# Output projection on the tensor engine at the end of the attention layer: wait distances and loop shape for two alternating PSUM buffers

A Trainium2 kernel in raw Bass, reviewed for correctness before it was run.

## The reference

~~~python
import numpy as np
import jax
import jax.numpy as jnp
def _softmax(x, axis=-1):
    return jax.nn.softmax(x, axis=axis)
def _gelu(x):
    return jax.nn.gelu(x, approximate=True)
def _silu(x):
    return jax.nn.silu(x)
def _sigmoid(x):
    return jax.nn.sigmoid(x)
def _layernorm(x, axis=-1, eps=1e-05):
    m = jnp.mean(x, axis=axis, keepdims=True)
    v = jnp.var(x, axis=axis, keepdims=True)
    return (x - m) / jnp.sqrt(v + eps)
def _scatter_add(tgt, idx, src, axis=0):
    return tgt.at[idx].add(src)
def _segment_sum(src, seg, n):
    return jax.ops.segment_sum(src, seg, n)
kernel_name = 'mk_gnn_preln_d2_gnn_r8_4da9fe'
def setup_inputs(seed: int=0):
    np.random.seed(seed)
    _w = jnp.asarray
    def _rec_inputs():
        import jax
        import jax.numpy as jnp
        _gk = jax.random.key(seed)
        x = -0.0003713 + 1 * jax.random.normal(jax.random.fold_in(_gk, 1), (6250, 128), jnp.float32)
        _s = jax.random.randint(jax.random.fold_in(_gk, 2), (100000,), 0, 6250, jnp.int32)
        _d = jax.random.randint(jax.random.fold_in(_gk, 3), (100000,), 0, 6250, jnp.int32)
        _loop = jnp.arange(6250, dtype=jnp.int32)
        src = jnp.concatenate([_s, _d, _loop])
        dst = jnp.concatenate([_d, _s, _loop])
        _o = jnp.argsort(dst, stable=True)
        src = src[_o]
        dst = dst[_o]
        edge_attr_128 = -6.47781e-05 + 0.999943 * jax.random.normal(jax.random.fold_in(_gk, 12), (206250, 128), jnp.float32)
        return (x, src, dst, edge_attr_128)
    x, src, dst, edge_attr_128 = _rec_inputs()
    def _L0_gnn_setup():
        import jax, jax.numpy as jnp
        import numpy as np
        N_NODES = 12500
        N_EDGES = 200000
        N_NODE_F = 128
        N_EDGE_F = 128
        N_GLOBAL_F = 64
        N_GRAPHS = 256
        HIDDEN = 128
        IN_DIM = N_NODE_F + N_EDGE_F + N_GLOBAL_F
        key = jax.random.key(seed)
        k1, k2, k3, k4, k5, k6 = jax.random.split(key, 6)
        node_feats = jax.random.normal(k1, (N_NODES, N_NODE_F), dtype=jnp.float32)
        edge_feats = jax.random.normal(k2, (N_EDGES, N_EDGE_F), dtype=jnp.float32)
        global_feats = jax.random.normal(k3, (N_GRAPHS, N_GLOBAL_F), dtype=jnp.float32)
        W = jax.random.normal(k4, (HIDDEN, IN_DIM), dtype=jnp.float32) * (1.0 / np.sqrt(IN_DIM))
        edge_index = jax.random.randint(k5, (2, N_EDGES), 0, N_NODES, dtype=jnp.int64)
        batch = jnp.sort(jax.random.randint(k6, (N_NODES,), 0, N_GRAPHS, dtype=jnp.int64))
        return {'node_feats': node_feats, 'edge_feats': edge_feats, 'global_feats': global_feats, 'W': W, 'edge_index': edge_index, 'batch': batch}
    _L0_gnn_all = _L0_gnn_setup()
    _L0_gnn_in = {k: v for k, v in _L0_gnn_all.items() if k in ('global_feats', 'W')}
    del _L0_gnn_all
    def _L1_gnn_setup():
        import jax, jax.numpy as jnp
        import numpy as np
        N_NODES = 12500
        N_EDGES = 75000
        DIM = 128
        key = jax.random.key(seed)
        ks = jax.random.split(key, 7)
        scale = 1.0 / np.sqrt(DIM)
        h = jax.random.normal(ks[0], (N_NODES, DIM), dtype=jnp.float32)
        edges = jax.random.randint(ks[1], (2, N_EDGES), 0, N_NODES, dtype=jnp.int32)
        Wq = jax.random.normal(ks[2], (DIM, DIM), dtype=jnp.float32) * scale
        Wk = jax.random.normal(ks[3], (DIM, DIM), dtype=jnp.float32) * scale
        Wv = jax.random.normal(ks[4], (DIM, DIM), dtype=jnp.float32) * scale
        Wp = jax.random.normal(ks[5], (DIM, DIM), dtype=jnp.float32) * scale
        bp = jnp.zeros((DIM,), dtype=jnp.float32)
        return {'h': h, 'edges': edges, 'Wq': Wq, 'Wk': Wk, 'Wv': Wv, 'Wp': Wp, 'bp': bp}
    _L1_gnn_all = _L1_gnn_setup()
    _L1_gnn_in = {k: v for k, v in _L1_gnn_all.items() if k in ('Wq', 'Wk', 'Wv', 'Wp', 'bp')}
    del _L1_gnn_all
    return {'x': x, 'src': src, 'dst': dst, 'edge_attr_128': edge_attr_128, 'L0_gnn_global_feats': _L0_gnn_in['global_feats'], 'L0_gnn_W': _L0_gnn_in['W'], 'L1_gnn_Wq': _L1_gnn_in['Wq'], 'L1_gnn_Wk': _L1_gnn_in['Wk'], 'L1_gnn_Wv': _L1_gnn_in['Wv'], 'L1_gnn_Wp': _L1_gnn_in['Wp'], 'L1_gnn_bp': _L1_gnn_in['bp']}
def reference(x, src, dst, edge_attr_128, L0_gnn_global_feats, L0_gnn_W, L1_gnn_Wq, L1_gnn_Wk, L1_gnn_Wv, L1_gnn_Wp, L1_gnn_bp):
    import jax
    import jax.numpy as jnp
    def _L0_gnn_ref(node_feats, edge_feats, global_feats, W, edge_index, batch):
        import jax, jax.numpy as jnp
        import numpy as np
        N_NODES = 12500
        N_EDGES = 200000
        N_NODE_F = 128
        N_EDGE_F = 128
        N_GLOBAL_F = 64
        N_GRAPHS = 256
        HIDDEN = 128
        IN_DIM = N_NODE_F + N_EDGE_F + N_GLOBAL_F
        n_nodes = node_feats.shape[0]
        idx_dst = edge_index[1]
        sums = jax.ops.segment_sum(edge_feats, idx_dst, num_segments=n_nodes)
        counts = jax.ops.segment_sum(jnp.ones((edge_feats.shape[0],), dtype=edge_feats.dtype), idx_dst, num_segments=n_nodes)
        mean_edge = sums / jnp.maximum(counts, 1.0)[:, None]
        out = jnp.concatenate([node_feats, mean_edge, global_feats[batch]], axis=1)
        h = jnp.einsum('ni,oi->no', out, W)
        return jax.nn.softplus(h) - jnp.log(jnp.asarray(2.0, dtype=h.dtype))
    def _L1_gnn_ref(h, edges, Wq, Wk, Wv, Wp, bp):
        import jax, jax.numpy as jnp
        import numpy as np
        N_NODES = 12500
        N_EDGES = 75000
        DIM = 128
        src, dst = (edges[0], edges[1])
        N, d = h.shape
        q = h @ Wq.T
        k = h @ Wk.T
        v = h @ Wv.T
        scores = jnp.sum(q[dst] * k[src], axis=1) / jnp.sqrt(jnp.asarray(d, h.dtype))
        max_per_dst = jax.ops.segment_max(scores, dst, num_segments=N)
        exp = jnp.exp(jnp.clip(scores - max_per_dst[dst], -50.0, 50.0))
        sum_per_dst = jax.ops.segment_sum(exp, dst, num_segments=N)
        alpha = exp / (sum_per_dst[dst] + 1e-09)
        alpha = jnp.nan_to_num(alpha, nan=0.0, posinf=0.0, neginf=0.0)
        agg = jax.ops.segment_sum(v[src] * alpha[:, None], dst, num_segments=N)
        return jax.nn.relu(agg @ Wp.T + bp + h)
    edge_index = jnp.stack([src, dst])
    batch0 = jnp.zeros((6250,), jnp.int32)
    h = jnp.maximum(_layernorm(x, axis=-1), 0.0)
    x = x + _L0_gnn_ref(h, edge_attr_128, L0_gnn_global_feats, L0_gnn_W, edge_index, batch0)
    h = jnp.maximum(_layernorm(x, axis=-1), 0.0)
    x = x + _L1_gnn_ref(h, edge_index, L1_gnn_Wq, L1_gnn_Wk, L1_gnn_Wv, L1_gnn_Wp, L1_gnn_bp)
    return x
_drawn_inputs = setup_inputs
def setup_inputs(seed=0):
    import zlib
    import numpy as np
    out = dict(_drawn_inputs(seed))
    spreads = {'L1_gnn_bp': (0.0, 0.1)}
    factors = {}
    for name, (base, spread) in spreads.items():
        noise = np.random.default_rng([zlib.crc32(name.encode()), seed]).standard_normal(out[name].shape)
        drawn = base * np.exp(spread * noise) if base else spread * noise
        out[name] = jnp.asarray(drawn.astype(out[name].dtype))
    for name, factor in factors.items():
        out[name] = (out[name] * factor).astype(out[name].dtype)
    return out
~~~

## The kernel before

This version passed the check below.

Parts that the change does not touch are left out, as marked.

~~~python
from contextlib import ExitStack
import concourse.bass as bass
from concourse import mybir
F32 = mybir.dt.float32
BF16 = mybir.dt.bfloat16
I32 = mybir.dt.int32
ALU = mybir.AluOpType
ACT = mybir.ActivationFunctionType
AX = mybir.AxisListType
P = 128
J = 13
GROUP = P * J
W = 60
WS = 64
NT = 125
CT = 5
RING = 4
BIG = 1.0e30
CLIP = 1.9287498479639178e-22
LN_EPS = 1e-5
LN_STEPS = 9
LN2 = 0.6931471805599453
def build(nc, x, src, dst, edge_attr, global_feats, W0, Wq, Wk, Wv, Wp, bp, out):
    N, D = x.shape
    E = src.shape[0]
    GF = global_feats.shape[1]
    assert D == P and N % (NT * CT) == 0
    G = -(-E // GROUP)
    LAST = E - GROUP
    REPEATED = (G - 1) * GROUP - LAST
    assert G % RING == 0 and G % 2 == 0 and 0 <= REPEATED < GROUP and G <= P
    TILES = N // NT
    CHUNKS = TILES // CT
    CN = CT * NT
    NW = -(-N // W)
    FIRST = 512
    NPAD = N + W
    SCALE = float(D) ** -0.5
    x_t = x.rearrange("(t p) d -> p t d", p=NT)
    out_t = out.rearrange("(t p) d -> p t d", p=NT)
    def group_edges(g):
        return edge_attr[bass.ds(g * GROUP, GROUP), :].rearrange("(p j) d -> p j d", j=J)
    def group_sources(g):
        return src[bass.ds(g * GROUP, GROUP)].rearrange("(p j) -> p j", j=J)
    with ExitStack() as ctx:
        def sb(name, shape, dt=F32):
            return ctx.enter_context(nc.sbuf_tensor(name, shape, dt))
        def ps(name, shape, dt=F32):
            return ctx.enter_context(nc.psum_tensor(name, shape, dt))
        def sem(name):
            return ctx.enter_context(nc.semaphore(name))
        h_table = nc.dram_tensor("h_table", [N, D], F32, kind="Internal").ap()
        h_table_t = h_table.rearrange("(t p) d -> p t d", p=NT)
        ident = sb("ident", [P, P])
        ones = sb("ones", [P, P])
# ... lines 56 to 61 left out
        Wqk = sb("Wqk", [P, P])
        Wvp = sb("Wvp", [P, P])
        g0 = sb("g0", [GF, 1])
        global_part = sb("global_part", [P, 1])
        bp_rep = sb("bp_rep", [NT, P])
        dst_f = sb("dst_f", [P, G * J])
        dst_w = sb("dst_w", [P, G * J])
# ... lines 69 to 79 left out
        X = sb("X", [NT, TILES, D])
# ... lines 81 to 84 left out
        QK = sb("QK", [P, NPAD])
# ... lines 86 to 109 left out
        def ln_tiles(name, n):
            return [sb(f"{name}_stats", [NT, n, 6])] + \
                [sb(f"{name}_{what}", [NT, n]) for what in ("mean2", "diff", "var", "rstd", "shift")]
        ln1 = ln_tiles("ln1", TILES)
        ln2 = ln_tiles("ln2", CT)
        var, rstd, shift = ln1[3:]
        var2, rstd2, shift2 = ln2[3:]
        def chunk_buffer(slot, half, parts=P):
            return rows[0:parts, slot].rearrange("p j d -> p (j d)")[:, half * 6 * D:half * 6 * D + CT * D]\
                .rearrange("p (t d) -> p t d", d=D)
        def flat(chunk):
            return chunk.rearrange("p t d -> p (t d)")[:, 0:CN]
        def by_tile(flat_chunk):
            return flat_chunk.rearrange("p (t n) -> p t n", n=NT)
        h1 = chunk_buffer(0, 0, NT)
        h1T = flat(chunk_buffer(0, 1))
        softp = flat(chunk_buffer(1, 0))
        positive = flat(chunk_buffer(1, 1))
        h2 = chunk_buffer(2, 0, NT)
        h2T = flat(chunk_buffer(2, 1))
        aggT = [flat(chunk_buffer(0, 0)), flat(chunk_buffer(0, 1))]
        h_in = [chunk_buffer(1, 0, NT), chunk_buffer(1, 1, NT)]
        y = [chunk_buffer(2, 0, NT), chunk_buffer(2, 1, NT)]
        pA = ps("pA", [P, 2, 512])
        pB = ps("pB", [P, 2, 512])
        pC = ps("pC", [P, 2, 512])
        pD = ps("pD", [P, 2, 512])
        def two_banks(t):
            return t[:, :, :].rearrange("p b n -> p (b n)")
        def node_tiles(t, width=P):
            return two_banks(t)[:, 0:CT * P].rearrange("p (t d) -> p t d", d=P)[:, :, 0:width]
        scores_ps = [two_banks(t)[:, 0:J * WS].rearrange("p (j n) -> p j n", n=WS)[:, :, 0:W] for t in (pB, pC)]
        turned_ps = pD[:, 0, 0:P]
        spread_ps = pD[:, 0, P:P + W]
# ... lines 144 to 221 left out
        agg_turn = sem("agg_turn")
        aggT_ready = sem("aggT_ready")
        bias_added = sem("bias_added")
        h_in_loaded = [sem(f"h_in_loaded{i}") for i in range(2)]
        out_mm = sem("out_mm")
        y_step = sem("y_step")
        y_ready = sem("y_ready")
        out_stored = [sem(f"out_stored{i}") for i in range(2)]
        GATHER = 16 * J
        WIDE = G
# ... lines 232 to 244 left out
        def _(sp):
# ... lines 246 to 249 left out
            for tile, source in ((W0_sb, W0), (Wq_sb, Wq), (Wk_sb, Wk), (Wv_sb, Wv), (Wp_sb, Wp)):
                sp.dma_start(tile[:, :], source).then_inc(weights_loaded, 16)
            sp.dma_start(bp_rep[:, :], bp.unsqueeze(0).to_broadcast([NT, P])).then_inc(weights_loaded, 16)
            sp.dma_start(g0[:, :], global_feats[0:1, :].rearrange("a f -> f a")).then_inc(weights_loaded, 16)
            sp.dma_start(X[:, :, :], x_t).then_inc(x_loaded, 16)
# ... lines 255 to 268 left out
            with sp.If(wide > 0):
                with sp.Fori(0, G - 1) as g:
                    load_edges(group_edges(g), 0, WIDE + g * NW)
                load_edges(last_edges, 0, WIDE + (G - 1) * NW)
            with sp.Fori(0, CHUNKS) as c:
                sp.wait_ge(h2_ready, c + 1)
                sp.dma_start(h_table_t[:, bass.ds(c * CT, CT), :], h2).then_inc(h2_stored, 16)
            def load_sources(source, slot, engine_done):
                for s, value in engine_done:
# ... lines 278 to 292 left out
            def load_h(c, slot):
                sp.dma_start(h_in[slot], h_table_t[:, bass.ds(c * CT, CT), :]).then_inc(h_in_loaded[slot], 16)
            def store_y(c, slot):
                sp.wait_ge(y_ready, c + 1)
                sp.dma_start(out_t[:, bass.ds(c * CT, CT), :], y[slot]).then_inc(out_stored[slot], 16)
            sp.wait_ge(sum_inverted, 1)
            load_h(0, 0)
            load_h(1, 1)
            with sp.Fori(0, CHUNKS // 2 - 1) as k:
                for i in range(2):
                    store_y(k * 2 + i, i)
                    load_h(k * 2 + i + 2, i)
            for i in range(2):
                store_y(CHUNKS - 2 + i, i)
            for i in range(2):
                sp.wait_ge(out_stored[i], 16 * (CHUNKS // 2))
        @block.gpsimd
        def _(pool):
# ... lines 311 to 314 left out
            pool.iota(window_iota[:, :], pattern=[[1, W]], base=0, channel_multiplier=0,
                      allow_small_or_imprecise_dtypes=True).then_inc(const_made, 1)
            pool.wait_ge(const_made, 5)
            pool.affine_select(out=ident[:, :], in_=ident[:, :], compare_op=ALU.not_equal, fill=1.0, base=0,
# ... lines 319 to 338 left out
            with pool.If(wide > 0):
                with pool.Fori(0, G) as g:
                    split_lowest(0, g + G, g * NW + WIDE)
            with pool.Fori(0, CHUNKS) as c:
                pool.wait_ge(inverse_ready, c + 1)
                pool.sem_inc(mean_turn, 1)
                a = acc[:, bass.ds(c * CN, CN)]
                pool.tensor_tensor(a, a, norm[:, bass.ds(c * CN, CN)], ALU.mult).then_inc(mean_ready, 1)
            pool.wait_ge(update_ready, CHUNKS)
            pool.memset(sums_norms[:, :, :], 0.0).then_inc(cleared, 1)
            last_row = pool.to_reg(N - 1)
            def gather(slot, loads, free):
# ... lines 351 to 353 left out
                for j in range(J):
                    pool.indirect_dma_start(
                        out=rows[:, slot, j, :], out_offset=None, in_=h_table,
                        in_offset=bass.IndirectOffsetOnAxis(ap=srcs[:, slot, j:j + 1], axis=0),
                        bounds_check=last_row).then_inc(gathered[slot], 16)
            pool.wait_ge(h2_stored, 16 * CHUNKS)
            pool.wait_ge(qk_ready, CHUNKS)
            pool.wait_ge(x1_ready, CHUNKS)
            for g in range(RING):
                gather(g, 16, 0)
# ... lines 364 to 369 left out
            def divide(slot, c, loads):
                pool.wait_ge(sum_inverted, c + 1)
                wait_if(pool, out_mm, c - 1)
                pool.sem_inc(agg_turn, 1)
                pool.tensor_tensor(aggT[slot], acc[:, bass.ds(c * CN, CN)], norm[:, bass.ds(c * CN, CN)],
                                   ALU.mult).then_inc(aggT_ready, 1)
                pool.wait_ge(h_in_loaded[slot], loads)
                pool.tensor_tensor(h_in[slot], h_in[slot], bp_rep[:, :].unsqueeze(1).to_broadcast([NT, CT, P]),
                                   ALU.add).then_inc(bias_added, 1)
            for i in range(2):
                divide(i, i, 16)
            with pool.Fori(1, CHUNKS // 2) as k:
                for i in range(2):
                    divide(i, k * 2 + i, (k + 1) * 16)
        @block.tensor
        def _(pe):
            pe.wait_ge(const_made, 6)
            pe.wait_ge(weights_loaded, 16 * 7)
            pe.transpose(pA[:, 0, 0:P], W0_sb[:, 0:D], ident[:, :])
            pe.transpose(pA[:, 0, P:2 * P], W0_sb[:, D:2 * D], ident[:, :])
            pe.transpose(pA[0:GF, 0, 2 * P:3 * P], W0_sb[:, 2 * D:2 * D + GF], ident[:, :])
            pe.transpose(pA[:, 0, 3 * P:4 * P], Wp_sb[:, :], ident[:, :]).then_inc(weight_turned, 1)
            pe.matmul(pA[:, 1, 0:P], Wq_sb[:, :], Wk_sb[:, :], start=True, stop=True).then_inc(weight_turned, 1)
            pe.wait_ge(weight_copied, 4)
            pe.matmul(pB[:, 0, 0:P], Wv_sb[:, :], WpT[:, :], start=True, stop=True)
            pe.matmul(pB[:, 0, P:P + 1], WgT[:, :], g0[:, :], start=True, stop=True).then_inc(weight_turned, 1)
            pe.wait_ge(prep, 3)
            pe.transpose(pD[0:G, 0, 0:P], low_p[:, :], ident[:, :])
            pe.transpose(pD[0:G, 0, P:2 * P], high_p[:, :], ident[:, :]).then_inc(bounds_turned, 1)
            pe.wait_ge(prep, 6)
            pe.matmul(pD[:, 1, 0:G], ones[0:G, :], low_diag[:, :], start=True, stop=True).then_inc(bounds_turned, 1)
            pe.transpose(pD[0:1, 1, P:P + G], high[:, :], ident[0:G, 0:G]).then_inc(bounds_turned, 1)
            def sums(slot, edge_slot, loads, n, m, lag):
                pe.wait_ge(edges_loaded[edge_slot], loads)
                pe.wait_ge(onehot_ready, n + 1)
                wait_if(pe, sums_added, n - lag + 1)
                hot = onehot16[slot]
                for j in range(J):
                    pe.matmul(pA[:, slot, W:2 * W], ones16[:, :], hot[:, j, :], start=(j == 0), stop=(j == J - 1))
                for j in range(J):
                    pe.matmul(pA[:, slot, 0:W], upper(rows[:, edge_slot])[:, j, :], hot[:, j, :],
                              start=(j == 0), stop=False)
                pe.wait_ge(residue_ready, m + 1)
                for j in range(J):
                    pe.matmul(pA[:, slot, 0:W], upper(residue[slot])[:, j, :], hot[:, j, :], start=False, stop=False)
                pe.wait_ge(lowest_ready, m + 1)
                for j in range(J):
                    mm = pe.matmul(pA[:, slot, 0:W], lowest[slot][:, j, :], hot[:, j, :],
                                   start=False, stop=(j == J - 1))
                mm.then_inc(sums_ready, 1)
            pe.wait_ge(weight_copied, 7)
            for g in range(RING):
                sums(g % 2, g, 16, g, g, 2)
            with pe.Fori(1, G // RING) as k:
                for i in range(RING):
                    sums(i % 2, i, (k + 1) * 16, k * RING + i, k * RING + i, 2)
            pe.wait_ge(base_ready, 1)
            wide = load_wide(pe)
            with pe.If(wide > 0):
                with pe.Fori(0, G) as g:
                    with pe.Fori(0, NW) as w:
                        sums(0, 0, (g + G // RING + 1) * 16, g * NW + w + WIDE, g + G, 1)
            def turn_h1(c):
                pe.wait_ge(h1_ready, c + 1)
                wait_if(pe, x1_ready, c - 1)
                for t in range(CT):
                    mm = pe.transpose(node_tiles(pA, NT)[:, t, :], h1[:, t, :], ident[0:NT, 0:NT])
                mm.then_inc(h1_turned, 1)
            def project(c):
                pe.wait_ge(h1T_ready, c + 1)
                pe.wait_ge(mean_ready, c + 1)
                wait_if(pe, positive_ready, c)
                for bank, first, n in ((0, 0, FIRST), (1, FIRST, CN - FIRST)):
                    pe.matmul(pB[:, bank, 0:n], WnT[:, :], h1T[:, first:first + n], start=True, stop=False)
                    mm = pe.matmul(pB[:, bank, 0:n], WeT[:, :], acc[:, bass.ds(c * CN + first, n)],
                                   start=False, stop=True)
                mm.then_inc(update_ready, 1)
            def turn_update(c, copied):
                pe.wait_ge(softp_summed, c + 1)
                pe.wait_ge(h1T_ready, copied)
                for t in range(CT):
                    mm = pe.transpose(node_tiles(pA)[0:NT, t, :], by_tile(softp)[:, t, :], ident[:, :])
                mm.then_inc(softp_turned, 1)
            def query(c):
                pe.wait_ge(h2_ready, c + 1)
                wait_if(pe, h2T_ready, c)
                for t in range(CT):
                    mm = pe.transpose(node_tiles(pC, NT)[:, t, :], h2[:, t, :], ident[0:NT, 0:NT])
                mm.then_inc(h2_turned, 1)
                pe.wait_ge(h2T_ready, c + 1)
                wait_if(pe, qk_stored, c)
                pe.matmul(pD[:, 0, 0:FIRST], Wqk[:, :], h2T[:, 0:FIRST], start=True, stop=True)
                pe.matmul(pD[:, 1, 0:CN - FIRST], Wqk[:, :], h2T[:, FIRST:CN],
                          start=True, stop=True).then_inc(qk_ready, 1)
            def update_chunk(c, first, last):
                project(c)
                if not last:
                    turn_h1(c + 1)
                if not first:
                    query(c - 1)
                turn_update(c, c + 1 if last else c + 2)
            pe.wait_ge(sums_added, G)
            turn_h1(0)
            update_chunk(0, True, False)
            with pe.Fori(1, CHUNKS - 1) as c:
                update_chunk(c, False, False)
            update_chunk(CHUNKS - 1, False, True)
            query(CHUNKS - 1)
            pe.wait_ge(qk_stored, CHUNKS)
            pe.wait_ge(qk_padded, 1)
            TURNS = [range(0, 4), range(4, 7), range(7, 10), range(10, 13)]
            def turn_rows(rows_slot, gathers, m, turns):
                if turns[0] == 0:
                    pe.wait_ge(gathered[rows_slot], gathers)
                for q in turns:
                    wait_if(pe, rowsT_ready, m * 4 + q - 1)
                    for a, j in enumerate(TURNS[q]):
                        mm = pe.transpose(pA[:, q % 2, a * P:(a + 1) * P], rows[:, rows_slot, j, :], ident[:, :])
                    mm.then_inc(rows_turned, 1)
            def scores(slot, base, n, m, lag):
                pe.wait_ge(rowsT_ready, m * 4 + 4)
                wait_if(pe, masked_ready, n - lag + 1)
                for j in range(J):
                    mm = pe.matmul(scores_ps[slot][:, j, :], rowsT[:, j, :], QK[:, bass.ds(base, W)],
                                   start=True, stop=True)
                mm.then_inc(scores_ready, 1)
            def turn_top(n):
                pe.wait_ge(tile_top_ready, n + 1)
                wait_if(pe, new_top_ready, n)
                pe.transpose(turned_ps, tile_top[:, :], ident[:, :]).then_inc(top_turned, 1)
            def spread_top(n):
                pe.wait_ge(const_made, 6)
                pe.wait_ge(group_top_ready, n + 1)
                pe.transpose(spread_ps, group_top[:, :].to_broadcast([W, P]), ident[0:W, 0:W]) \
                    .then_inc(top_spread, 1)
            def aggregate(rows_slot, n, tiles):
                if tiles[0] == 0:
                    pe.wait_ge(probs_ready, n + 1)
                    wait_if(pe, agg_added, n)
                for j in tiles:
                    pe.matmul(agg_ps, rows[:, rows_slot, j, :], probs[:, j, :],
                              start=(j == 0), stop=(j == J - 1))
                if tiles[-1] == J - 1:
                    pe.wait_ge(prob_sum_ready, n + 1)
                    pe.matmul(sum_ps, ones[:, :], prob_sum[:, :], start=True, stop=True).then_inc(agg_ready, 1)
            ALL, EARLY, LATE = range(J), range(0, 6), range(6, J)
            def edge_step(i, g, next_gathers, first=False, last=False):
                scores(i % 2, load_base(pe, g), g, g, 2)
                if not last:
                    turn_rows((i + 1) % RING, next_gathers, g + 1, (0, 1))
                if not first:
                    aggregate((i - 1) % RING, g - 1, EARLY)
                if not last:
                    turn_rows((i + 1) % RING, next_gathers, g + 1, (2, 3))
                turn_top(g)
                if not first:
                    aggregate((i - 1) % RING, g - 1, LATE)
                spread_top(g)
            turn_rows(0, GATHER, 0, (0, 1, 2, 3))
            for g in range(RING):
                edge_step(g, g, (2 if g == RING - 1 else 1) * GATHER, first=(g == 0))
            with pe.Fori(1, G // RING - 1) as k:
                for i in range(RING):
                    edge_step(i, k * RING + i, (k + (2 if i == RING - 1 else 1)) * GATHER)
            for i in range(RING):
                edge_step(i, G - RING + i, G // RING * GATHER, last=(i == RING - 1))
            aggregate((G - 1) % RING, G - 1, ALL)
            with pe.If(wide > 0):
                with pe.Fori(0, G) as g:
                    turn_rows(0, (g + G // RING + 1) * GATHER, g + G, (0, 1, 2, 3))
                    with pe.Fori(0, NW) as w:
                        n = g * NW + w + WIDE
                        scores(0, w * W, n, g + G, 1)
                        turn_top(n)
                        spread_top(n)
                        aggregate(0, n, ALL)
            with pe.Fori(0, CHUNKS // 2) as k:
                for i in range(2):
                    c = k * 2 + i
                    pe.wait_ge(aggT_ready, c + 1)
                    pe.wait_ge(y_step, k * 2 + i)
                    for t in range(CT):
                        mm = pe.matmul(node_tiles((pB, pC)[i])[0:NT, t, :], by_tile(aggT[i])[:, t, :], Wvp[:, :],
                                       start=True, stop=True)
                    mm.then_inc(out_mm, 1)
        @block.scalar
        def _(act):
            act.wait_ge(base_ready, 1)
            wide = load_wide(act)
            def root(v, r, turn):
                act.wait_ge(var_ready, turn)
                act.activation(r[:, :], v[:, :], ACT.Ln).then_inc(log_ready, 1)
                act.wait_ge(log_ready, turn)
                act.activation(r[:, :], r[:, :], ACT.Exp, scale=-0.5).then_inc(root_ready, 1)
            def make_h1(c):
                wait_if(act, h1_turned, c)
                act.wait_ge(stats_ready, 1)
                for t in range(CT):
                    a = act.activation(h1[:, t, :], X[:, bass.ds(c * CT + t, 1), :].squeeze(1), ACT.Relu,
                                       bias=shift[:, bass.ds(c * CT + t, 1)], scale=rstd[:, bass.ds(c * CT + t, 1)])
                a.then_inc(h1_ready, 1)
            def copy_h1T(c):
                act.wait_ge(h1_turned, c + 1)
                wait_if(act, update_ready, c)
                act.activation(by_tile(h1T), node_tiles(pA, NT), ACT.Copy).then_inc(h1T_ready, 1)
            def log_part(c):
                act.wait_ge(update_ready, c + 1)
                wait_if(act, softp_turned, c)
                act.activation(softp, two_banks(pB)[:, 0:CN], ACT.Abs, bias=global_part[:, 0:1]) \
                    .then_inc(softp_step, 1)
                act.wait_ge(softp_step, c * 2 + 1)
                act.activation(softp, softp, ACT.Exp, scale=-1.0).then_inc(softp_step, 1)
                act.wait_ge(softp_step, c * 2 + 2)
                act.activation(softp, softp, ACT.Ln, bias=1.0).then_inc(softp_ready, 1)
            def store_query(c):
                act.wait_ge(qk_ready, c + 1)
                act.wait_ge(stats_ready, 1)
                act.activation(QK[:, bass.ds(c * CN, CN)], two_banks(pD)[:, 0:CN], ACT.Copy,
                               scale=SCALE).then_inc(qk_stored, 1)
            def make_h2(c):
                root(var2, rstd2, c + 2)
                act.wait_ge(ln2_ready, c + 1)
                wait_if(act, h2_turned, c)
                wait_if(act, h2_stored, c * 16)
                act.sem_inc(h2_turn, 1)
                for t in range(CT):
                    a = act.activation(h2[:, t, :], X[:, bass.ds(c * CT + t, 1), :].squeeze(1), ACT.Relu,
                                       bias=shift2[:, t:t + 1], scale=rstd2[:, t:t + 1])
                a.then_inc(h2_ready, 1)
            def update_chunk(c, first=False, after=2):
                log_part(c)
                if after >= 1:
                    copy_h1T(c + 1)
                if after >= 2:
                    make_h1(c + 2)
                if not first:
                    store_query(c - 1)
                make_h2(c)
            root(var, rstd, 1)
            make_h1(0)
            copy_h1T(0)
            make_h1(1)
            update_chunk(0, first=True)
            with act.Fori(1, CHUNKS - 2) as c:
                update_chunk(c)
            update_chunk(CHUNKS - 2, after=1)
            update_chunk(CHUNKS - 1, after=0)
            store_query(CHUNKS - 1)
            TURNS = [range(0, 4), range(4, 7), range(7, 10), range(10, 13)]
            def copy_rowsT(m, n):
                for q, tiles in enumerate(TURNS):
                    act.wait_ge(rows_turned, m * 4 + q + 1)
                    if q == 0:
                        wait_if(act, scores_ready, n)
                    a, b = tiles[0], tiles[-1] + 1
                    act.activation(rowsT[:, a:b, :],
                                   pA[:, q % 2, 0:(b - a) * P].rearrange("p (j e) -> p j e", e=P),
                                   ACT.Copy).then_inc(rowsT_ready, 1)
            def exps(slot, n, lag):
                act.wait_ge(drop_ready, n + 1)
                wait_if(act, scaled, n - lag + 1)
                act.activation(rescale[:, slot], drop[:, :], ACT.Exp).then_inc(rescale_ready, 1)
                act.wait_ge(centred_ready, n + 1)
                act.activation(centred, centred, ACT.Exp).then_inc(exp_ready, 1)
            copy_rowsT(0, 0)
            for g in range(2):
                copy_rowsT(g + 1, g + 1)
                exps(g, g, 2)
            with act.Fori(1, G // 2 - 1) as k:
                for i in range(2):
                    g = k * 2 + i
                    copy_rowsT(g + 1, g + 1)
                    exps(i, g, 2)
            copy_rowsT(G - 1, G - 1)
            exps(0, G - 2, 2)
            exps(1, G - 1, 2)
            with act.If(wide > 0):
                with act.Fori(0, G) as g:
                    copy_rowsT(g + G, g * NW + WIDE)
                    with act.Fori(0, NW) as w:
                        exps(0, g * NW + w + WIDE, 1)
        @block.vector
        def _(dve):
            dve.wait_ge(dst_loaded, 32)
            dve.tensor_copy(dst_f[:, :], dst_i).then_inc(prep, 1)
            dve.wait_ge(prep, 1)
            by_group = dst_f[:, :].rearrange("p (g j) -> p g j", j=J)
            dve.tensor_reduce(low_p[:, :], by_group, AX.X, ALU.min).then_inc(prep, 1)
            dve.tensor_reduce(high_p[:, :], by_group, AX.X, ALU.max).then_inc(prep, 1)
            dve.wait_ge(weight_turned, 1)
            dve.tensor_copy(WnT[:, :], pA[:, 0, 0:P]).then_inc(weight_copied, 1)
            dve.tensor_copy(WeT[:, :], pA[:, 0, P:2 * P]).then_inc(weight_copied, 1)
            dve.tensor_copy(WgT[:, :], pA[0:GF, 0, 2 * P:3 * P]).then_inc(weight_copied, 1)
            dve.tensor_copy(WpT[:, :], pA[:, 0, 3 * P:4 * P]).then_inc(weight_copied, 1)
            dve.wait_ge(weight_turned, 2)
            dve.tensor_copy(Wqk[:, :], pA[:, 1, 0:P]).then_inc(weight_copied, 1)
            dve.wait_ge(bounds_turned, 1)
            dve.tensor_reduce(low[:, :], pD[0:G, 0, 0:P], AX.X, ALU.min).then_inc(prep, 1)
            dve.tensor_reduce(high[:, :], pD[0:G, 0, P:2 * P], AX.X, ALU.max).then_inc(prep, 1)
            dve.wait_ge(prep, 5)
            dve.wait_ge(const_made, 6)
            dve.tensor_scalar(low_diag[:, :], ident[0:G, 0:G], low[:, 0:1], None, ALU.mult).then_inc(prep, 1)
            dve.wait_ge(bounds_turned, 3)
            dve.tensor_copy(base_i[:, :], pD[0:1, 1, 0:G]).then_inc(prep, 1)
            dve.tensor_copy(span_row[:, :], pD[0:1, 1, 0:G]).then_inc(prep, 1)
            dve.wait_ge(prep, 8)
            dve.tensor_tensor(span_row[:, :], pD[0:1, 1, P:P + G], span_row[:, :], ALU.subtract).then_inc(prep, 1)
            dve.wait_ge(prep, 9)
            dve.tensor_reduce(widest[:, :], span_row[:, :], AX.X, ALU.max).then_inc(prep, 1)
            dve.wait_ge(prep, 10)
            dve.tensor_scalar(wide_i[:, :], widest[:, :], float(W), None, ALU.is_ge).then_inc(base_ready, 1)
            dve.wait_ge(repeated_masked, 1)
            dve.tensor_tensor(dst_w[:, :].rearrange("p (g j) -> p g j", j=J), by_group,
                              pD[:, 1, 0:G].unsqueeze(2).to_broadcast([P, G, J]), ALU.subtract).then_inc(prep, 1)
            dve.wait_ge(weight_turned, 3)
            dve.tensor_copy(Wvp[:, :], pB[:, 0, 0:P]).then_inc(weight_copied, 1)
            dve.tensor_copy(global_part[:, :], pB[:, 0, P:P + 1]).then_inc(weight_copied, 1)
            dve.wait_ge(prep, 11)
            dve.wait_ge(zeroed, 1)
            def make_onehot(hot, cols, used, ready):
                wait_if(dve, sums_ready, used)
                dve.tensor_tensor(hot, over_tiles(window_iota[:, :]), over_window(cols),
                                  ALU.is_equal).then_inc(ready, 1)
            def split_residue(slot, edge_slot, loads, used):
                dve.wait_ge(edges_loaded[edge_slot], loads)
                wait_if(dve, sums_ready, used)
                dve.tensor_tensor(residue[slot], rows[:, edge_slot], upper(rows[:, edge_slot]), ALU.subtract) \
                    .then_inc(residue_ready, 1)
            def add_sums(slot, base, n):
                dve.wait_ge(sums_ready, n + 1)
                wait_if(dve, sums_added, n)
                a = sums_norms[:, :, bass.ds(base, W)]
                dve.tensor_tensor(a, a, pA[:, slot, 0:2 * W].rearrange("p (s n) -> p s n", n=W), ALU.add) \
                    .then_inc(sums_added, 1)
            def group_cols(t, g):
                return t[:, bass.ds(g * J, J)]
            def edge_parts(i, g, loads):
                make_onehot(onehot16[i % 2], group_cols(dst_w, g), g - 1, onehot_ready)
                split_residue(i % 2, i, loads, g - 1)
            edge_parts(0, 0, 16)
            for g in range(1, RING):
                edge_parts(g, g, 16)
                add_sums((g - 1) % 2, load_base(dve, g - 1), g - 1)
            with dve.Fori(1, G // RING) as k:
                for i in range(RING):
# ... lines 715 to 740 left out
            dve.wait_ge(x_loaded, 16)
            with dve.Fori(0, CHUNKS) as c:
                for t in range(CT):
                    dve.bn_stats(ln1[0][:, bass.ds(c * CT + t, 1), :].squeeze(1),
                                 X[:, bass.ds(c * CT + t, 1), :].squeeze(1)).then_inc(ln_step, 1)
            def ln_scale(tiles, turn, before, done):
                st, mean2, diff, var, r, sh = (t[:, :] if len(t.shape) == 2 else t for t in tiles)
# ... lines 748 to 776 left out
            def update_chunk(c, first=False, after=2):
                dve.wait_ge(softp_step, c * 2 + 1)
                dve.tensor_scalar(positive, two_banks(pB)[:, 0:CN], global_part[:, 0:1], 0.0, ALU.add, ALU.max) \
                    .then_inc(positive_ready, 1)
                if not first:
# ... lines 782 to 786 left out
                dve.wait_ge(stats_ready, 1)
                xc = X[:, bass.ds(c * CT, CT), :]
                dve.scalar_tensor_tensor(out=xc, in0=node_tiles(pA)[0:NT], scalar=-LN2, in1=xc,
                                         op0=ALU.add, op1=ALU.add).then_inc(x1_ready, 1)
                dve.wait_ge(stats_ready, 1)
                dve.wait_ge(x1_ready, c + 1)
                wait_if(dve, h2_ready, c)
                for t in range(CT):
                    dve.bn_stats(ln2[0][:, t, :], X[:, bass.ds(c * CT + t, 1), :].squeeze(1)).then_inc(ln_step, 1)
                ln_scale(ln2, c + 2, c * (CT + LN_STEPS) + TILES + LN_STEPS + CT, ln2_ready)
                if after >= 2:
                    invert_counts(c + 2)
            def copy_h2T(c):
                dve.wait_ge(h2_turned, c + 1)
                wait_if(dve, qk_ready, c)
                dve.tensor_copy(by_tile(h2T), node_tiles(pC, NT)).then_inc(h2T_ready, 1)
            ln_scale(ln1, 1, TILES, stats_ready)
            dve.wait_ge(sums_added, G)
            invert_counts(0)
            invert_counts(1)
            update_chunk(0, first=True)
            with dve.Fori(1, CHUNKS - 2) as c:
                update_chunk(c)
            update_chunk(CHUNKS - 2, after=1)
            update_chunk(CHUNKS - 1, after=0)
            copy_h2T(CHUNKS - 1)
            dve.wait_ge(cleared, 2)
            def make_mask(slot, cols, n, lag):
# ... lines 815 to 874 left out
            make_mask(0, group_cols(dst_w, 0), 0, 2)
            edge_step(0, 0, first=True)
            edge_step(1, 1)
            with dve.Fori(1, G // 2 - 1) as k:
                for i in range(2):
                    edge_step(i, k * 2 + i)
            edge_step(0, G - 2)
            edge_step(1, G - 1, last=True)
            add_aggregate(1, load_base(dve, G - 1), G - 1)
            with dve.If(wide > 0):
# ... lines 885 to 904 left out
            def finish(slot, c, stored):
                dve.wait_ge(out_mm, c + 1)
                dve.wait_ge(bias_added, c + 1)
                wait_if(dve, out_stored[slot], stored)
                dve.tensor_tensor(y[slot], node_tiles((pB, pC)[slot])[0:NT], h_in[slot], ALU.add) \
                    .then_inc(y_step, 1)
                dve.wait_ge(y_step, c + 1)
                dve.wait_ge(sum_bounded, 1)
                dve.scalar_tensor_tensor(out=y[slot], in0=y[slot], scalar=0.0, in1=X[:, bass.ds(c * CT, CT), :],
                                         op0=ALU.max, op1=ALU.add).then_inc(y_ready, 1)
            dve.wait_ge(agg_added, G)
            invert_sums(0)
            invert_sums(1)
            for i in range(2):
                finish(i, i, 0)
                invert_sums(i + 2)
            with dve.Fori(1, CHUNKS // 2 - 1) as k:
                for i in range(2):
                    finish(i, k * 2 + i, k * 16)
                    invert_sums(k * 2 + i + 2)
            for i in range(2):
                finish(i, CHUNKS - 2 + i, (CHUNKS // 2 - 1) * 16)
_INS = ["x", "src", "dst", "edge_attr_128", "L0_gnn_global_feats", "L0_gnn_W", "L1_gnn_Wq", "L1_gnn_Wk",
        "L1_gnn_Wv", "L1_gnn_Wp", "L1_gnn_bp"]
def kernel(**inputs):
# ... lines 930 to 935 left out
    for name in _INS:
        a = _np.ascontiguousarray(inputs[name])
        arrays[f"in_{name}_dram"] = a
        args.append(nc.dram_tensor(f"in_{name}_dram", a.shape, _mybir.dt.from_np(a.dtype), kind="ExternalInput").ap())
    out = nc.dram_tensor("out_dram", inputs["x"].shape, F32, kind="ExternalOutput").ap()
# ... lines 941 to 944 left out
~~~

## The change

The last phase multiplies each chunk's aggregated messages by the fused weight `Wvp` on the tensor engine, and the vector engine then adds the residual and applies the relu. The two PSUM tensors `pB` and `pC` already alternate by chunk, but chunk c used to wait until the vector engine had consumed chunk c-1. The change makes chunk c wait only for the consumer of chunk c-2, the last user of the same PSUM tensor, so that projection and finishing overlap. The first two chunks are peeled off the loop because nothing earlier in this phase needs waiting for.

~~~diff
--- before.py
+++ after.py
@@ -542,17 +542,20 @@
                         scores(0, w * W, n, g + G, 1)
                         turn_top(n)
                         spread_top(n)
                         aggregate(0, n, ALL)
-            with pe.Fori(0, CHUNKS // 2) as k:
+            def project_aggregate(i, c):
+                pe.wait_ge(aggT_ready, c + 1)
+                wait_if(pe, y_step, c - 1)
+                for t in range(CT):
+                    mm = pe.matmul(node_tiles((pB, pC)[i])[0:NT, t, :], by_tile(aggT[i])[:, t, :], Wvp[:, :],
+                                   start=True, stop=True)
+                mm.then_inc(out_mm, 1)
+            for i in range(2):
+                project_aggregate(i, i)
+            with pe.Fori(1, CHUNKS // 2) as k:
                 for i in range(2):
-                    c = k * 2 + i
-                    pe.wait_ge(aggT_ready, c + 1)
-                    pe.wait_ge(y_step, k * 2 + i)
-                    for t in range(CT):
-                        mm = pe.matmul(node_tiles((pB, pC)[i])[0:NT, t, :], by_tile(aggT[i])[:, t, :], Wvp[:, :],
-                                       start=True, stop=True)
-                    mm.then_inc(out_mm, 1)
+                    project_aggregate(i, k * 2 + i)
         @block.scalar
         def _(act):
             act.wait_ge(base_ready, 1)
             wide = load_wide(act)
~~~

## The check

The check is the build for the chip, then a run in the instruction-level simulator with its race detector on. The run must end, and the outputs must be finite and agree with the reference within bounds. The ways it can end:

A. it passes
B. a data race: two accesses to the same memory (SBUF, PSUM or DRAM) that nothing orders, a PSUM bank conflict among them
C. a semaphore race: a wait that different increments can meet, or an increment or clear that is not ordered with a wait and can change what the wait sees
D. deadlock or hang: instructions wait on each other for ever, whether the build finds the cycle, the simulator stops, or the run times out
E. NaN or inf turns up in an output or on the way
F. wrong values: finite, but they differ from the reference by more than the check allows
G. a read of memory that was never written or still holds another tile's data, or an access out of bounds
H. the build refuses the kernel: no space, an operand or instruction that the hardware rules do not allow, or a check of the builder such as low-precision accumulation
I. the chip stops the program with an error

## The review, before the run

The change touches only the tensor engine's last loop. The sizes are N = 6250, TILES = 50 and CHUNKS = 10.

**PSUM reuse, the main risk.** Chunk c writes `node_tiles((pB, pC)[i])` with i = c mod 2. The only reader in this phase is the first instruction of `finish(slot, c, stored)`, which carries `.then_inc(y_step, 1)`. `finish` runs in the order 0 to 9, so `y_step >= c - 1` means chunks 0 to c-2 have been read.
- c = 2 waits for 1, after finish(0) has read `pB`.
- c = 3 waits for 2, after finish(1) has read `pC`.
- c = 9 waits for 8, after finish(7) has read `pC`.

The distance is exact. The second instruction of `finish` reads only `y` and `X`.

**Bank conflict.** Writing `pC` for chunk c+1 can now overlap the read of `pB` for chunk c. Each tensor is `[P, 2, 512]` in F32, which is two whole 2 KiB banks, so the overlapping accesses use different banks. The Trainium skill's page "PSUM — Partial Sum Buffer" names bank × quadrant as the unit of collision. The five 128-column outputs occupy columns 0–511 and 512–639, and none crosses a bank. Each is `start=True, stop=True`, so no open sum can be cleared.

**First use of `pB` and `pC`.** Chunk 1 loses its old `y_step >= 1`, and this place deserves the least trust. `pB` and `pC` last held `scores_ps` for groups G-2 and G-1. Before this loop the tensor engine has already passed `pe.wait_ge(tile_top_ready, n + 1)` and `pe.wait_ge(probs_ready, n + 1)` for n = G-1. Both results derive from the masked scores, so the score reads are finished.

In addition, `aggT_ready >= 2` comes from `divide(1, 1, 16)`. That waits for `sum_inverted >= 2`, and the vector engine issues those inversions after `dve.wait_ge(agg_added, G)`. Chunk 0 already relied on this chain in the passing version. The inner lines that mask the scores are not shown, but they are unchanged.

**`aggT` buffers.** The pool engine writes slot c mod 2 after `wait_if(pool, out_mm, c - 1)`, so chunk c-2's matmuls are done. The tensor engine reads after `aggT_ready >= c + 1`. Running ahead leaves both waits sound.

**Counts.** Two peeled calls plus `pe.Fori(1, CHUNKS // 2)`, k = 1 to 4 with two calls each, give 10 increments of `out_mm`. `finish` needs `out_mm` up to 10, and the pool engine needs up to 8. `aggT_ready` reaches 10, and the largest wait on it is 10. In the shown code, `out_mm` and `y_step` each rise from one engine in program order, so no foreign increment can meet a wait.

**`wait_if` with -1 and 0.** Chunks 0 and 1 pass c-1 = -1 and 0. Existing calls already pass such values: `wait_if(pool, out_mm, c - 1)` for c = 0 and 1, and `n - lag + 1` for n = 0 with lag 2. Inside the loop the value is at least 1, and its form matches existing register expressions.

**Deadlock.** Every new wait is weaker than the one it replaces. finish(0) needs `out_mm` 1 and `bias_added` 1, which need only the first inversions and loads. invert_sums(2) follows it and feeds divide(2). The chain advances as before.

**Other buffers.** `h_in` is reloaded only after `y_ready`, and `y` is rewritten only after `out_stored`. Neither depends on the removed wait.

**Numerics and build.** Operands, shapes, slots and order of matmuls are the same, so values should not change. `project_aggregate` shadows nothing shown, and its matmuls use static addresses.

Chances: A 95%, B 2%, C 1%, D 0.5%, E 0.2%, F 0.5%, G 0.2%, H 0.5%, I 0.1%.

Forecast: A

## The result

The version passed the check.

## Why

The run shows that this version passes. The explanation below is drawn from the code as printed. No earlier try and no run with a part left out is shown, so the slips named here were not run.

**Reuse distance on `pB` and `pC`.** Chunk c writes `node_tiles((pB, pC)[i])` with i = c mod 2, so the previous user of that tensor in this phase is chunk c-2. Its reader is the first instruction of `finish`, which carries `.then_inc(y_step, 1)`. `finish` runs in chunk order on one engine, so `wait_if(pe, y_step, c - 1)` lets chunk c start once chunks 0 to c-2 have been read. For c = 2 the value is 1, which finish(0) supplies. For c = 9 it is 8, and finish(7) supplies the eighth increment. A wait of `c - 2` would by itself no longer order chunk 2 against finish(0). In this code `aggT_ready` would still seem to order them: the vector engine calls `invert_sums(2)` after finish(0) has waited for its own `y_step`, and `divide` for chunk 2 waits for `sum_inverted` 3, provided each `invert_sums` call raises that semaphore once.

**Two tensors at once.** The matmuls of chunk c+1 may now run while the vector engine reads chunk c. This is safe because `pB` and `pC` are each `ps(..., [P, 2, 512])` in fp32, which is two whole 2 KiB banks, so the two engines work in different banks. Had both halves of the alternation shared a bank, the longer distance would have allowed a bank conflict.

**First use after the edge phase.** The old loop made chunk 1 wait for `y_step` 1, and the new call passes 0. What guards `pC` is an older chain. `pe.wait_ge(aggT_ready, c + 1)` asks for 2, which `divide(1, 1, 16)` supplies after `pool.wait_ge(sum_inverted, c + 1)`. The vector engine calls `invert_sums` only after `dve.wait_ge(agg_added, G)`. The tensor engine has also passed `pe.wait_ge(probs_ready, n + 1)` for the last group, and those probabilities come from the scores. Chunk 0 already relied on this chain in the version before, which passed.

**Counts.** Two peeled calls plus `pe.Fori(1, CHUNKS // 2)`, with k = 1 to 4 and two calls each, make 10 increments of `out_mm`. The largest wait on it is `dve.wait_ge(out_mm, c + 1)` with c = 9, which is 10. If the loop had still started at 0 after the peeling, chunks 0 and 1 would have stood in the code twice, which makes 12 increments as written where there are only 10 chunks.

**`aggT`.** The pool engine refills a slot after `wait_if(pool, out_mm, c - 1)`, that is, after the matmuls of chunk c-2. That wait did not change and still fits.

**Not settled.** The bodies of `wait_if` and `invert_sums` and the lines that mask the scores are left out, so their part in the chain is inferred from their calls. Nothing shown says whether the `wide` branch was taken in this run. No timing is shown, so whether the overlap gains speed is not settled either.

## On a chip

The pass leaves open how the new overlap of matmul writes and vector reads behaves in time on a chip, and a chip run is not shown. The Trainium skill's page "PSUM — Partial Sum Buffer" reports that two engines on different banks run clean on trn2, and the declared shapes of `pB` and `pC` put the overlapping accesses in different banks.

## The review in hindsight

The forecast of A was right. The step that decided it was matching each value of `c - 1` to the `finish` call that supplies it, at c = 2, 3 and 9, together with the two-bank size of each tensor.

The review also singled out the right weak place: chunk 1, which lost its wait on `y_step`. It closed that place through `aggT_ready`, `sum_inverted` and `agg_added`, with part of the chain resting on lines that are left out.

One small gap remains. The statement that `pB` and `pC` last held scores for groups G-2 and G-1 is true only when the `wide` branch is skipped. If that branch is taken, `scores(0, w * W, n, g + G, 1)` makes a window the last user of `pB`. The same argument still holds there, since `aggregate(0, n, ALL)` waits for `probs_ready` of that window, but the review did not say so.

## What to carry to other kernels

When a wait on a pair of alternating buffers is loosened, match each trip's wait value to the increment made by the last reader of the same buffer, including the first trip after a peel and the last trip. For the trips that no longer wait at all, find what orders them against the buffer's user in the phase before. Recount the increments after peeling a loop, and check that PSUM buffers which may now be in use together lie in different banks.
